# A change to a kernel

A Trainium2 kernel in raw Bass. Each change is traced through the code before it is run; then its result is given, and at the end why.

## The inputs

From the reference program:

~~~python
kernel_name = 'mk_adaln_ffn_d1_seqx_r2_ff45a4'
~~~

The reference program's inputs, by name, type and shape:

~~~text
x: float32 [32, 128, 2048]
cond_128: float32 [32, 128]
fside_S_0: float32 [128]
L0_cond_weight: float32 [128, 32, 9]
L0_cond_c_weight: float32 [128, 128]
L0_ffn_gate: float32 [8, 16]
L0_ffn_kernel: float32 [2048, 2048]
L0_ffn_bias: float32 [2048]
L0_ffn_lora_A: float32 [16, 32, 2048]
L0_ffn_lora_B: float32 [16, 2048, 32]
L0_ffn_lora_A_shared: float32 [32, 2048]
L0_ffn_lora_B_shared: float32 [2048, 32]
~~~

## The kernel

This version passes the check below. Parts that the changes do not touch are left out, as marked.

~~~python
from contextlib import ExitStack
import concourse.bass as bass
from concourse import mybir
F32 = mybir.dt.float32
F32R = mybir.dt.float32r
ALU = mybir.AluOpType
AX_X = mybir.AxisListType.X
P = 128
NS, CH, L = 32, 128, 2048
GR, TAPS = 4, 9
GC = CH // GR
S4 = 4
WIN = 16
HALF = L // 2
NCH = WIN // 2
XW = P + 2
NB, RANK, NL = 8, 32, 16
# ... lines 18 to 20 left out
NP = NS // 2
SLOTS = 11
NU = 7 * NP
QU = 6 * NP
QS = NP // 2
NV = NS
# ... lines 27 to 29 left out
PAIR_AT = {2: (0,), 3: (1,), 4: (2,), 5: (3,), 6: (4,), 8: (5,), 10: (6,), 12: (7,), 13: (8,), 14: (9,)}
PAIR_SPLIT = {5: 0, 7: 1, 9: 2, 11: 3, 12: 4, 13: 5}
# ... lines 32 to 41 stand in the diff
    u: (((u - 1) // 2, (u - 1) % 2),) for u in range(3, 11)}
TAPS_OF = [(2, 1, 1, 0, 12, 0), (5, 0, 2, 0, 4, 12), (3, 2, 1, 0, 12, 4), (1, 0, 1, 4, 12, 0), (4, 3, 1, 0, 8, 8),
           (0, 3, 0, 8, 12, 0)]
GROUPS = (2, 0, 3, 1)
OUTER = (5, 0)
def build(nc, x, cond, conv_bias, conv_w, c_weight, gate, W, ffn_bias, lora_A, lora_B, lora_As, lora_Bs, out):
    def dram(name, shape, dt=F32):
        return nc.dram_tensor(name, shape, dt, kind="Internal").ap()
    ctx_d = dram("ctx_d", (NS, CH))
    mixed_A = dram("mixed_A", (2, P, NB, RK, NCH * R8))
    mixed_B = dram("mixed_B", (NB * R8, RK, L))
    shared_B = dram("shared_B", (RANK, L))
    part_1 = dram("part_1", (NP, P, P))
    part_2 = dram("part_2", (NP, P, P))
    ax_first = dram("ax_first", (NP, P, P))
    axs_2 = dram("axs_2", (NP, P, 2, P))
    axs_d = dram("axs_d", (NP, P, 2, P))
# ... lines 59 to 65 stand in the diff
            return ctx.enter_context(nc.sbuf_tensor(name, shape, dt))
        def sem(name):
            return ctx.enter_context(nc.semaphore(name))
        w_hi = sb("w_hi", [P, SLOTS, HALF], F32R)
        w_lo = sb("w_lo", [P, SLOTS, HALF], F32R)
        y_t = sb("y_t", [P, 2, NCH, 2, P], F32R)
        st = sb("st", [P, 4, HALF])
        g = sb("g", [P, 8, HALF])
        x_raw = sb("x_raw", [P, L])
# ... lines 75 to 82 left out
        as_sb = sb("as_sb", [P, 2, NCH, RANK])
        a_parts = sb("a_parts", [P, NCH, 2 * R2], F32R)
        ident = sb("ident", [P, P])
        ax_tmp = sb("ax_tmp", [P, 2 * P])
        ax = sb("ax", [P, P])
        ax_prev = sb("ax_prev", [P, P])
        ax_diff = sb("ax_diff", [P, P])
        axd_hl = sb("axd_hl", [P, 2, P], F32R)
        ax_hl = sb("ax_hl", [P, 2, 2, P], F32R)
# ... lines 92 to 95 left out
        acc = ctx.enter_context(nc.psum_tensor("acc", [P, 2, 2, 512], F32))
        cps = ctx.enter_context(nc.psum_tensor("cps", [P, 4, 512], F32))
# ... lines 98 to 105 left out
        y_in_buf = [g[:, 2 + b] for b in range(2)]
        xres = [g[:, 4 + b] for b in range(2)]
        stage = [g[:, 6 + b] for b in range(2)]
        u2_buf = [g[:, b] for b in range(2)]
        other = [x_raw[:, b * HALF:(b + 1) * HALF] for b in range(2)]
        a11_buf = [g[:, 2 + b] for b in range(2)]
        s1_buf = g[:, 4]
        s2_buf = b_raw[:]
        ax_ps = cps[:, 2, 0:2 * P]
        ax_words = ax_hl[:].bitcast(F32)
# ... lines 116 to 119 left out
        xq_flat = x_q[:].rearrange("p a b c -> p (a b c)")
        xh_flat, xl_flat = (t[:].rearrange("p a b c -> p (a b c)") for t in (x_hi, x_lo))
        cw_flat = cw[:].rearrange("p a g d m -> p (a g d m)")
        pair_w = [(w_hi[:, k], w_lo[:, k]) for k in (4, 5, 6)] + [
            (xh_flat[:, k * HALF:(k + 1) * HALF], xl_flat[:, k * HALF:(k + 1) * HALF]) for k in range(2)] + [
            (cw_flat[:, 0:HALF], cw_flat[:, HALF:2 * HALF])] + [(w_hi[:, k], w_lo[:, k]) for k in (7, 8, 9, 10, 0, 1, 2, 3)]
# ... lines 126 to 135 stand in the diff
        pass_bank = {EV_P1: cps[:, 0, :], EV_L11: cps[:, 1, :], EV_P6: cps[:, 2, :], EV_P5: cps[:, 3, :],
                     EV_P7: acc[:, 0, 0, :], EV_L22: acc[:, 0, 1, :], EV_L12: acc[:, 1, 0, :], EV_L21: acc[:, 1, 1, :]}
        pass_out = [[g[:, 6], g[:, 0]], [g[:, 7], g[:, 1]]]
# ... lines 139 to 205 left out
        bias_ready = sem("bias_ready")
# ... lines 207 to 217 left out
        form_done = sem("form_done")
# ... lines 219 to 228 left out
        xq_act = sem("xq_act")
        xq_dve = sem("xq_dve")
# ... lines 231 to 236 left out
        yc_out = [sem("yc_out0"), sem("yc_out1")]
        a1_in = [sem("a1_in0"), sem("a1_in1")]
        s1_ready = sem("s1_ready")
        s2_ready = sem("s2_ready")
        other_in = [sem("other_in0"), sem("other_in1")]
        diff_ready = sem("diff_ready")
        s_out = [sem("s_out0"), sem("s_out1")]
        y_in = [sem("y_in0"), sem("y_in1")]
        y_hi_ready = sem("y_hi_ready")
        y_lo_ready = sem("y_lo_ready")
# ... lines 247 to 250 left out
        ax_done = sem("ax_done")
# ... lines 252 to 254 left out
        ax_ready = sem("ax_ready")
# ... lines 256 to 265 left out
        axd_out = sem("axd_out")
        axs_in = [sem("axs_in0"), sem("axs_in1")]
        b_in = sem("b_in")
        bsh_in = sem("bsh_in")
        b_hi_ready = sem("b_hi_ready")
# ... lines 271 to 281 stand in the diff
        evac_dve = sem("evac_dve")
        evac_u = sem("evac_u")
        stage_in = [sem("stage_in0"), sem("stage_in1")]
        stage_out = [sem("stage_out0"), sem("stage_out1")]
        xres_in = [sem("xres_in0"), sem("xres_in1")]
        pre_added = sem("pre_added")
# ... lines 288 to 294 left out
        def has_conv(u):
            return u < NU and u // NP in (0, 2)
# ... lines 297 to 302 left out
        def conv_sample(v):
# ... lines 304 to 311 stand in the diff
            return conv_index(u + 2) if has_conv(u + 2) else None
        def lora_index(u):
            return LORA_PHASES.index(u // NP) * NP + u % NP
# ... lines 315 to 320 left out
        def b_index(u):
            return lora_index(u) // 2
# ... lines 323 to 330 left out
        def _(sp):
# ... lines 332 to 362 left out
            def load_pair(n):
                k = NCH * 6 + n
                i, j = divmod(n, 2)
                sp.wait_ge(w_lo_ready, k - 3)
                sp.wait_ge(form_out, 64 * (NCH + 4))
# ... lines 368 to 380 stand in the diff
                    sp.wait_ge(stage_out[q], 16 * (QU // 2))
                else:
# ... lines 383 to 401 stand in the diff
                f, b = u // NP, u % NP // 2
# ... lines 403 to 408 left out
            def load_y(u):
                f, p, b = u // NP, u % NP, u % 2
                if f == 1:
                    sp.wait_ge(yc_out[1], 16 * (p + 1))
                    if p < 2:
                        sp.wait_ge(form_out, 64 * NCH)
                elif f == 3 and p < 2:
                    sp.wait_ge(s2_ready, NP - 1 + p)
                elif f == 4:
# ... lines 418 to 441 stand in the diff
                if f == 6:
                    sp.wait_ge(u4_out[p % 2], 16 * (p // 2 + 1))
                src = {1: E1_d, 2: E1_d, 3: U2_d, 4: U3_d, 5: U3_d, 6: U4_d}[f]
                sp.dma_start(stage[b], src[p]).then_inc(stage_in[b], 16)
            def load_xres(u):
                f, p, b = u // NP, u % NP, u % 2
                n = lora_index(u)
                if n >= 2:
                    sp.wait_ge(pre_added, n - 1)
# ... lines 451 to 457 left out
            def load_b(u):
                f, b = u // NP, u % NP // 2
                n = b_index(u)
                cols = slice(0, HALF) if f in (1, 4) else slice(HALF, L)
                if n >= 1:
                    sp.wait_ge(b_lo_ready, n)
                if f == 1 and b == 0:
                    sp.wait_ge(bmix_out, 16 * NP)
                    sp.wait_ge(bs_out, 64)
                if f == 4 and b == 0:
                    sp.wait_ge(y_lo_ready, 3 * NP)
                    sp.wait_ge(s_out[1], 16 * NP)
                for rows in (0, R2):
                    sp.dma_start(b_raw[rows:rows + RANK, :], mixed_B.rearrange("(b r) k m -> b k r m", b=NB)[b][:, :, cols]
                                 ).then_inc(b_in, 16)
                if b == 0 and f != 6:
                    for rows in (RANK, R2 + RANK):
                        sp.dma_start(b_raw[rows:rows + RANK, :], shared_B[:, cols]).then_inc(bsh_in, 16)
# ... lines 476 to 542 left out
            for u in range(1, QU):
# ... lines 544 to 547 left out
                if pf == 1:
# ... lines 549 to 561 stand in the diff
                if f in LORA_PHASES:
# ... lines 563 to 565 left out
                if f in (1, 3, 4):
                    n = {1: 0, 3: NP, 4: 2 * NP}[f] + p
                    sp.wait_ge(part_out, 16 * ((NP if f == 4 else 0) + p + 1))
                    if n >= 1:
                        sp.wait_ge(ax_ready, NP + n)
                    sp.dma_start(ax_prev[:], (part_2 if f == 4 else part_1)[p]).then_inc(axp_in, 16)
# ... lines 572 to 645 left out
                    load_t(f + 1, NCH - 1)
# ... lines 647 to 681 stand in the diff
                sp.wait_ge(u4_out[b], 16 * (NP // 2))
        @block.gpsimd
        def _(pool):
# ... lines 685 to 689 left out
            for j in range(NCH):
# ... lines 691 to 695 left out
                for i, quarter in enumerate((B11, B12, B21, B22)):
                    V.dma_start(g[:, 2 + i], quarter[j]).then_inc(form_in, 16)
# ... lines 698 to 703 stand in the diff
                if c >= 1:
                    pool.wait_ge(form_out, 64 * (NCH + c))
                V.dma_start(xq_flat[:, 0:HALF], B22[c]).then_inc(form_in, 16)
                V.dma_start(xq_flat[:, HALF:2 * HALF], B22[c + 4]).then_inc(form_in, 16)
                pool.wait_ge(form_in, 64 * NCH + 32 * (c + 1))
                V.tensor_tensor(b22, b22, b12, ALU.subtract).then_inc(form_done, 1)
                V.tensor_tensor(b12, b12, b11, ALU.subtract).then_inc(form_done, 1)
                pool.wait_ge(form_done, 4 * NCH + 4 * c + 2)
                V.tensor_tensor(b11, b22, b11, ALU.add).then_inc(form_done, 1)
                pool.wait_ge(form_done, 4 * NCH + 4 * c + 3)
                V.tensor_tensor(b21, b21, b11, ALU.subtract).then_inc(form_done, 1)
# ... lines 715 to 740 stand in the diff
            def split_t(f, c):
# ... lines 742 to 747 left out
                A.copy(w_hi[:, k % SLOTS], st[:, k % 4]).then_inc(w_hi_ready, 1)
            def split_pair(n):
# ... lines 750 to 759 left out
                A.copy(pair_w[n][0], st[:, k % 4]).then_inc(w_hi_ready, 1)
            def hi_part(n):
                q, i = divmod(n, 7)
                if n >= YS:
                    act.wait_ge(pass_ev, EVS * ((n - YS) // 7) + EV_OF[(n - YS) % 7])
                elif n == 0:
                    act.wait_ge(conv_done, 4 * NV)
# ... lines 767 to 784 stand in the diff
            def x_rearrange(v):
                act.wait_ge(x_in, 16 * (v + 1))
                x_split_wait(act, v - 1)
                for gr in range(2):
                    for r in range(S4):
                        ins = x_rearrange_one(gr, r)
                ins.then_inc(xq_act, 1)
            def x_split_half(i):
                A.copy(x_hi[:, 2 * i:2 * i + 2], x_q[:, 2 * i:2 * i + 2]).then_inc(x_hi_ready, 1)
# ... lines 794 to 799 left out
            def y_hi(u):
                f, b = u // NP, u % 2
                if u >= 2:
                    act.wait_ge(main_done, u - 1)
                    if in_ax(u - 2):
                        act.wait_ge(ax_done, ax_index(u - 2) + 1)
                if f == 0:
                    act.wait_ge(y_evac, 4 * (u + 1))
                    src = g[:, 0]
                elif f == 2:
# ... lines 810 to 816 stand in the diff
                    src = y_in_buf[b]
                A.copy(y_buf[b][:, :, 0, :], src.rearrange("p (k o) -> p k o", o=P)).then_inc(y_hi_ready, 1)
            def a_split(u):
                f, p = u // NP, u % NP
                a = ax_index(u)
                if a >= 1:
                    act.wait_ge(ax_done, a)
# ... lines 824 to 846 left out
            def rearrange_0(i, rows):
                gr = GROUPS[i]
                for r in rows:
                    ins = A.copy(x_q[r * GC:(r + 1) * GC, gr, :, 1:1 + P],
# ... lines 851 to 1021 left out
            hi_part(0)
            split_pair(6)
            hi_part(1)
            split_pair(7)
            hi_part(2)
            split_pair(8)
            for q in range(QS):
                n = 7 * q
                b_split(QU + 2 * q)
                if q == 0:
# ... lines 1032 to 1038 stand in the diff
                hi_part(n + 5)
                if q == 0:
                    split_pair(12)
# ... lines 1042 to 1051 stand in the diff
            V = nc.vector
            def split_t(f, c):
                k = NCH * f + c
                dve.wait_ge(w_hi_ready, k + 1)
                V.tensor_tensor(w_lo[:, k % SLOTS], st[:, k % 4], w_hi[:, k % SLOTS].bitcast(F32), ALU.subtract
                                ).then_inc(w_lo_ready, 1)
            def split_pair(n):
                k = NCH * 6 + n
                dve.wait_ge(w_hi_ready, k + 1)
# ... lines 1061 to 1073 stand in the diff
                        dve.wait_ge(y_lo_ready, QU + 7 * (q - 1) + 6)
                    V.tensor_tensor(s_one, a21, a22, ALU.add).then_inc(sums_ready, 1)
                    dve.wait_ge(sums_ready, 4 * q + 1)
                    V.tensor_tensor(s_two, s_one, a11, ALU.subtract).then_inc(sums_ready, 1)
                elif which == 1:
                    dve.wait_ge(sums_ready, 4 * q + 2)
                    dve.wait_ge(y_lo_ready, QU + 7 * q + 3)
                    V.tensor_tensor(s_two, a12, s_two, ALU.subtract).then_inc(sums_ready, 1)
# ... lines 1082 to 1106 stand in the diff
                for gr in range(2, GR):
                    x_rearrange_group(gr)
            def x_rearrange_group(gr):
                for r in range(S4):
                    ins = V.tensor_copy(x_q[r * GC:(r + 1) * GC, gr, :, 1:1 + P],
                                        x_raw[gr * GC:(gr + 1) * GC, r:L:S4].rearrange("p (w j) -> p j w", j=S4))
                if gr == GR - 1:
                    ins.then_inc(xq_dve, 1)
# ... lines 1115 to 1149 left out
            def sums(u):
                p = u % NP
                dve.wait_ge(y_evac, 4 * (NP + p + 1))
                if p >= 1:
                    dve.wait_ge(s_out[0], 16 * p)
                else:
                    dve.wait_ge(pre_added, NP - 1)
                V.tensor_tensor(s1_buf, g[:, 1], g[:, 0], ALU.add).then_inc(s1_ready, 1)
                dve.wait_ge(s1_ready, p + 1)
                dve.wait_ge(a1_in[p % 2], 16 * (p // 2 + 1))
                if p >= 1:
                    dve.wait_ge(s_out[1], 16 * p)
# ... lines 1162 to 1183 stand in the diff
                dve.wait_ge(y_hi_ready, u + 1)
                V.tensor_tensor(y_buf[b][:, :, 1, :], src.rearrange("p (k o) -> p k o", o=P),
                                y_buf[b][:, :, 0, :].bitcast(F32), ALU.subtract).then_inc(y_lo_ready, 1)
            def a_split(u):
                f, p = u // NP, u % NP
                if p == 0:
                    dve.wait_ge(as_hi_ready, AX_PHASES.index(f) + 1)
                    V.tensor_tensor(a_parts[:, :, R2 + RANK:2 * R2], as_sb[:, 1 if f in (1, 4) else 0],
                                    a_parts[:, :, RANK:R2].bitcast(F32), ALU.subtract)
# ... lines 1193 to 1221 left out
            def sum_ax(u):
# ... lines 1223 to 1235 left out
                if f == 0:
                    V.tensor_tensor(ax[:], ax_tmp[:, 0:P], ax_tmp[:, P:2 * P], ALU.add).then_inc(ax_ready, 1)
                else:
# ... lines 1239 to 1246 stand in the diff
                    V.tensor_tensor(ax_diff[:], ax_diff[:], ax[:], ALU.subtract).then_inc(axd_ready, 1)
# ... lines 1248 to 1251 left out
            for buf in (ax_prev, ax_diff):
                V.memset(buf[:], 0.0).then_inc(gpair_zero, 1)
# ... lines 1254 to 1267 left out
            def rearrange_0(i, rows):
                gr = GROUPS[i]
                for r in rows:
                    ins = V.tensor_copy(x_q[r * GC:(r + 1) * GC, gr, :, 1:1 + P],
# ... lines 1272 to 1354 left out
            for j in range(2):
                for row in (R2, R2 + RANK):
                    ins = V.tensor_copy(ax_hl[row:row + 1, j, 1, :], ax_tmp[row:row + 1, P:2 * P])
# ... lines 1358 to 1369 left out
            def evac_u4(pu):
                i = pu - 5 * NP
                dve.wait_ge(lora_done, lora_index(pu) + 1)
# ... lines 1373 to 1375 left out
                V.tensor_tensor(u2_buf[pu % 2], acc_flat[pu % 2], u2_buf[pu % 2], ALU.add).then_inc(evac_u, 1)
# ... lines 1377 to 1383 stand in the diff
                if pf in (1, 4):
                    n = final_index(pu)
                    dve.wait_ge(ax_hi_ready, n + 1)
                    V.tensor_tensor(ax_hl[R2:P, pu % 2, 0, :], ax[R2:P, :], ax_hl[R2:P, pu % 2, 0, :].bitcast(F32),
                                    ALU.subtract).then_inc(ax_lo_ready, 1)
                if pf == 4:
                    dve.wait_ge(axd_hi_ready, pu % NP + 1)
                    V.tensor_tensor(axd_hl[R2:P, 0, :], ax_diff[R2:P, :], axd_hl[R2:P, 0, :].bitcast(F32), ALU.subtract
# ... lines 1392 to 1443 left out
                        split_t(f + 1, c)
# ... lines 1445 to 1451 stand in the diff
            pass_sums(0, 1)
            pre_add(QU - 1)
            split_pair(8)
            for q in range(QS):
# ... lines 1456 to 1462 stand in the diff
                    pass_sums(0, 2)
                    split_pair(9)
                lo_part(n + 4)
                if q == 0:
                    split_pair(10)
# ... lines 1468 to 1498 stand in the diff
            def apart(v, i):
                gr = GROUPS[i]
                pe.wait_ge(evac_act if v < NP else evac_dve, v - 2 + i // 2)
                for blk, row, col, k0, k1, t0 in TAPS_OF:
                    if blk in OUTER:
                        n = 0 if t0 == 0 else 256
                        ins = T.matmul(acc[:, (v + 1 + i // 2) % 2, i % 2, n:n + 256], x_hi[:, gr, row, col:col + P],
                                       cw_both[:, :, gr, k0 * GC:k1 * GC], start=True, stop=True)
                ins.then_inc(conv_done, 1)
            def conv(v):
                for i, gr in enumerate(GROUPS):
# ... lines 1510 to 1529 left out
                    n, last = 0, 13 if outer_apart(v) else 17
                    for blk, row, col, k0, k1, t0 in TAPS_OF:
                        for xs, ws in ((x_hi, 0), (x_hi, 1), (x_lo, 0)):
                            if outer_apart(v) and blk in OUTER and xs is x_hi:
                                continue
                            ins = T.matmul(cps[:, gr, t0 * GC:(t0 + k1 - k0) * GC], xs[:, gr, row, col:col + P],
# ... lines 1536 to 1708 left out
            def pass_product(q, i, ev, joined=False):
                n = 7 * q + i
                pe.wait_ge(y_lo_ready, QU + n + 1)
                for c in range(NCH // 2):
# ... lines 1713 to 1716 left out
                    for part, h in ((0, 0), (0, 1), (1, 0)):
                        ins = T.matmul(pass_bank[ev], y_part[n % YS][:, c, part, :], pair_w[k][h][:, cols],
                                       start=(c == 0 and part == 0 and h == 0),
                                       stop=(c == NCH // 2 - 1 and part == 1 and not joined))
                ins.then_inc(pass_ev, 1)
            def pass_lora(q, j, h, ev, alone=False):
                u = QU + 2 * q + j
                pe.wait_ge(b_lo_ready, b_index(u) + 1)
# ... lines 1725 to 1746 stand in the diff
                else:
# ... lines 1748 to 1765 stand in the diff
                if has_conv(u + 1):
# ... lines 1767 to 1770 left out
            for q in range(QS):
# ... lines 1772 to 1788 left out
~~~

## The check

Each version is built for the chip and then run in the instruction-level simulator with its race detector on. The run must end, and the outputs must be finite and agree with the reference within bounds. A version can fail by a data race, a semaphore race, a deadlock, NaN or inf, wrong values, a read of memory that it has not written, or a refusal by the build. The simulator fills memory that was never written with NaN and refuses most reads of bytes that still belong to an earlier tile. The race detector takes semaphore waits and drains, with what follows from them, as order. Queue order serves between TensorE's matmuls and transposes, except in the row-tile case below; on another engine it does not order a compute instruction's write after an earlier compute instruction's read, whatever the distance. It also counts as data races, when nothing orders them, two engines on one PSUM bank and 32-partition quadrant, reads included; two matmuls from different row tiles of one tiling mode into one bank and quadrant; and two Pool instructions in which different Q7 cores both read or both write the same 16 partitions, the cores being counted from each operand's start partition. A wait on an engine's compute instruction covers its earlier compute instructions. Most reads of SBUF or PSUM bytes last written under another tensor's name are refused, padding included.

## Change 1, to the kernel above

~~~diff
--- before.py
+++ after.py
@@ -32,10 +32,12 @@
 EV_P1, EV_P2, EV_P6, EV_L11, EV_P5, EV_P7, EV_L22, EV_P3, EV_L12, EV_P4, EV_L21 = range(1, 12)
 EVS = 11
 EV_OF = (EV_P1, EV_P2, EV_P6, EV_P5, EV_P7, EV_P3, EV_P4)
-SUMS = (("E1", 0, 0), ("U2", 0, 1), ("P5", 0, 1), ("P5", 1, 1), ("U3", 1, 1), ("U3", 1, 0))
-SUMS_E1, SUMS_U2, SUMS_P5, SUMS_P5B, SUMS_U3B, SUMS_U3 = range(1, 7)
-ADDS = ((EV_L11, 0, 0, SUMS_E1), (EV_L22, 1, 1, SUMS_U3B), (EV_L12, 0, 1, SUMS_P5), (EV_L21, 1, 0, SUMS_U3))
+ADD_E1, ADD_U2, ADD_L11, ADD_P5, ADD_P5B, ADD_U3B, ADD_L22, ADD_U3_21, ADD_L12, ADD_L21 = range(1, 11)
+ADDS = (("E1", 0, 0, None), ("U2", 0, 1, None), (EV_L11, 0, 0, ADD_E1), (EV_P5, 0, 1, ADD_U2), (EV_P5, 1, 1, None),
+        ("U3", 1, 1, ADD_P5B), (EV_L22, 1, 1, ADD_U3B), ("U3", 1, 0, None), (EV_L12, 0, 1, ADD_P5),
+        (EV_L21, 1, 0, ADD_U3_21))
 NADD = len(ADDS)
+LAST_ADD = (ADD_L11, ADD_L22, ADD_L12, ADD_L21)
 YS = 5
 STAGE_AT = {2: (0,), 3: (1,), 4: (2, 3), 6: (4,), 9: (5,), 12: (6,)}
 FORM_AT = {u: ((j, 0), (j, 1)) for u, j in ((2, 0), (11, 5), (12, 6), (13, 7))} | {
@@ -59,7 +61,7 @@
     T4_d, T5_d, T6_d, T7_d = (dram(n, (NCH, P, HALF)) for n in ("T4", "T5", "T6", "T7"))
     V4_d, V5_d, V6_d, V7_d = (dram(n, (NCH // 2, P, 512)) for n in ("V4", "V5", "V6", "V7"))
     A11_d, A12_d, A22_d = (dram(n, (NP, P, HALF)) for n in ("A11", "A12", "A22"))
-    A21_d, S1_d, S2_d = (dram(n, (NP, P, HALF)) for n in ("A21", "S1", "S2"))
+    A21_d, S1_d = (dram(n, (NP, P, HALF)) for n in ("A21", "S1"))
     E1_d, U2_d, U3_d, U4_d = (dram(n, (NP, P, HALF)) for n in ("E1", "U2", "U3", "U4"))
     with ExitStack() as ctx:
         def sb(name, shape, dt=F32):
@@ -126,10 +128,12 @@
         y_part = [cw_flat[:, 2 * HALF:3 * HALF].rearrange("p (c h o) -> p c h o", h=2, o=P)] + [
             y_t[:, b, h * 4:(h + 1) * 4] for b in range(2) for h in range(2)]
         s_one, s_two = (xq_flat[:, k * 512:(k + 1) * 512] for k in range(2))
-        pass_sum_buf = {"E1": xq_flat[:, 1024:1536], "U2": xq_flat[:, 1536:2048], "U3": xq_flat[:, 1024:1536],
-                        "P5": as_sb[:].rearrange("p h k r -> p (h k r)")}
-        part_src = [y_in_buf[0][:, 0:512], y_in_buf[0][:, 512:HALF], s_two, s_one, s_one, s_two,
-                    y_in_buf[1][:, 512:HALF]]
+        e1_buf, u2_sum, u3_sum = xq_flat[:, 1024:1536], xq_flat[:, 1536:2048], xq_flat[:, 1024:1536]
+        ap_flat = a_parts[:].rearrange("p c r -> p (c r)")
+        pass_ax = [[ax_hl[:, j] for j in range(2)],
+                   [ap_flat[:, j * 256:(j + 1) * 256].rearrange("p (k o) -> p k o", o=P) for j in range(2)]]
+        pass_y = [y_in_buf, other]
+        part_src = [[y[0][:, 0:512], y[0][:, 512:HALF], s_two, s_one, s_one, s_two, y[1][:, 512:HALF]] for y in pass_y]
         V1, V3 = B22[0:4][:, :, 0:512], B22[4:8][:, :, 512:HALF]
         V2 = B22[4:8][:, :, 0:512]
         PAIR_SRC = [V1, V2, V6_d, V5_d, V7_d, V3, V4_d]
@@ -271,11 +275,10 @@
         b_lo_ready = sem("b_lo_ready")
         sums_ready = sem("sums_ready")
         pass_ev = sem("pass_ev")
+        pass_res = [sem("pass_res0"), sem("pass_res1")]
         pass_copied = sem("pass_copied")
         pass_u = sem("pass_u")
-        pass_summed = sem("pass_summed")
         pass_added = sem("pass_added")
-        pass_pre = sem("pass_pre")
         main_done = sem("main_done")
         lora_done = sem("lora_done")
         evac_act = sem("evac_act")
@@ -304,8 +307,6 @@
             return 2 * (v % NP) + v // NP
         def y_index(u):
             return u - NP if u // NP == 1 else u - 2 * NP
-        def diff_index(u):
-            return (NP if u // NP == 6 else 0) + u % NP
         def next_x(u):
             if u in (2 * NP - 3, 2 * NP - 2):
                 return NP if u == 2 * NP - 3 else None
@@ -368,13 +369,7 @@
                 sp.dma_start(st[:, k % 4].rearrange("p (c m) -> p c m", m=512),
                              PAIR_SRC[i][2 * j:2 * j + 2].rearrange("c p m -> p c m")).then_inc(t_in[k % 4], 16)
             def load_pass_out(q, j):
-                u = QU + 2 * q + j
-                p = u % NP
-                if q == 0:
-                    sp.wait_ge(pre_added, lora_index(u) - 1)
-                else:
-                    sp.wait_ge(pass_pre, 2 * (q - 1) + j + 1)
-                sp.dma_start(xres[j], x[2 * p][:, HALF:L]).then_inc(xres_in[j], 16)
+                p = 2 * q + j
                 if q >= 2:
                     sp.wait_ge(stage_out[j], 16 * (QU // 2) + 32 * (q - 1))
                 elif j == 0:
@@ -383,19 +378,29 @@
                     sp.wait_ge(u4_out[q], 16 * (NP // 2))
                 sp.wait_ge(u4_out[p % 2], 16 * (p // 2 + 1))
                 sp.dma_start(pass_out[q % 2][j], U4_d[p]).then_inc(stage_in[j], 16)
-            def load_pass_y(u):
-                q, j = divmod(u - QU, 2)
-                if j == 0:
-                    sp.wait_ge(sums_ready, 4 * q)
-                    sp.wait_ge(y_lo_ready, QU + 7 * (q - 1) + 2)
-                else:
-                    sp.wait_ge(y_lo_ready, QU + 7 * q)
-                sp.dma_start(y_in_buf[j], A12_d[u % NP]).then_inc(y_in[j], 16)
-                sp.wait_ge(diff_ready, diff_index(u) - 1)
-                sp.dma_start(other[j], S2_d[u % NP]).then_inc(other_in[j], 16)
+            def load_pass_y(q, j):
+                u = QU + 2 * q + j
+                if q == 1:
+                    sp.wait_ge(bias_ready, 2)
+                    sp.wait_ge(diff_ready, NP)
+                else:
+                    sp.wait_ge(y_lo_ready, QU + 7 * (q - 1))
+                    sp.wait_ge(sums_ready, 4 * (q - 1))
+                sp.wait_ge(y_in[j], 16 * (y_index(u) // 2))
+                sp.dma_start(pass_y[q % 2][j], A12_d[u % NP]).then_inc(y_in[j], 16)
+            def load_pass_ax(q, j):
+                if q == 0:
+                    sp.wait_ge(lora_done, lora_index(QU + j) - 1)
+                elif q == 1:
+                    sp.wait_ge(ax_done, 4 * NP)
+                else:
+                    sp.wait_ge(pass_ev, EVS * (q - 2) + (EV_L12, EV_L21)[j])
+                sp.wait_ge(axd_out, 16 * NP)
+                sp.wait_ge(axs_in[j], 16 * ((QU + 2 * q - 5 * NP) // 2))
+                sp.dma_start(pass_ax[q % 2][j].bitcast(F32), axs_d[2 * q + j]).then_inc(axs_in[j], 16)
             def store_pass(q, n):
-                j, h = ADDS[n][1:3]
-                sp.wait_ge(pass_added, NADD * q + n + 1)
+                j, h = ((0, 0), (1, 1), (0, 1), (1, 0))[n]
+                sp.wait_ge(pass_added, NADD * q + LAST_ADD[n])
                 sp.dma_start(out[2 * (2 * q + j)][:, HALF + h * 512:HALF + (h + 1) * 512],
                              pass_out[q % 2][j][:, h * 512:(h + 1) * 512]).then_inc(stage_out[j], 16)
             def load_a(u):
@@ -418,24 +423,21 @@
                     sp.wait_ge(yc_out[1], 16 * (NP + p + 1))
                 elif f == 5:
                     sp.wait_ge(s_out[0], 16 * (p + 1))
+                elif f == 6:
+                    sp.wait_ge(s_out[1], 16 * NP)
                 if u - 2 >= NP and (f != 3 or p >= 2):
                     sp.wait_ge(y_lo_ready, u - 1)
                 src = {1: A12_d, 3: A11_d, 4: A22_d, 5: S1_d, 6: A12_d}[f]
                 sp.dma_start(y_in_buf[b], src[p]).then_inc(y_in[b], 16)
             def load_other(u):
-                f, p, b = u // NP, u % NP, u % 2
-                if f == 3:
-                    sp.wait_ge(yc_out[0], 16 * (NP + p + 1))
-                    if p < 2:
-                        sp.wait_ge(xq_act, NV - 1)
-                        sp.wait_ge(xq_dve, NV - 1)
-                else:
-                    sp.wait_ge(s_out[1], 16 * NP)
-                    if p < 2:
-                        sp.wait_ge(bias_ready, 2)
-                if diff_index(u) >= 2:
-                    sp.wait_ge(diff_ready, diff_index(u) - 1)
-                sp.dma_start(other[b], (A21_d if f == 3 else S2_d)[p]).then_inc(other_in[b], 16)
+                p, b = u % NP, u % 2
+                sp.wait_ge(yc_out[0], 16 * (NP + p + 1))
+                if p < 2:
+                    sp.wait_ge(xq_act, NV - 1)
+                    sp.wait_ge(xq_dve, NV - 1)
+                else:
+                    sp.wait_ge(diff_ready, p - 1)
+                sp.dma_start(other[b], A21_d[p]).then_inc(other_in[b], 16)
             def load_stage(u):
                 f, p, b = u // NP, u % NP, u % 2
                 sp.wait_ge(stage_out[b], 16 * (u // 2))
@@ -549,13 +551,12 @@
                     sp.wait_ge(ax_ready, ax_index(pu) + 1)
                     sp.dma_start(ax_first[pu % NP], ax[:]).then_inc(ax1_out, 16)
                 if f == 2:
-                    for i, (ready, buf, dst) in enumerate(((s1_ready, s1_buf, S1_d), (s2_ready, s2_buf, S2_d))):
-                        sp.wait_ge(ready, p + 1)
-                        sp.dma_start(dst[p], buf).then_inc(s_out[i], 16)
+                    sp.wait_ge(s1_ready, p + 1)
+                    sp.dma_start(S1_d[p], s1_buf).then_inc(s_out[0], 16)
                 for w in {3 * NP - 2: (), 3 * NP - 1: (3 * NP, 3 * NP + 1)}.get(u, (u + 2,)):
                     if w < NU and w // NP in (1, 3, 4, 5, 6):
                         load_y(w)
-                    if w < NU and w // NP in (3, 6):
+                    if w < NU and w // NP == 3:
                         load_other(w)
                 if f in (2, 3):
                     load_stage(u)
@@ -647,35 +648,30 @@
             load_b(QU)
             for j in range(2):
                 load_pair(10 + j)
-                load_pass_out(0, j)
+                load_pass_ax(0, j)
+            load_pass_out(0, 0)
+            load_pass_out(0, 1)
             for q in range(QS):
-                u = QU + 2 * q
                 if q >= 1:
+                    store_pass(q - 1, 2)
                     store_pass(q - 1, 3)
                 if q + 1 < QS:
-                    load_pass_y(u + 2)
-                for j in range(2):
-                    if q == 0:
-                        sp.wait_ge(lora_done, lora_index(u + j) - 1)
-                    else:
-                        sp.wait_ge(pass_ev, EVS * (q - 1) + (EV_L12, EV_L21)[j])
-                    sp.wait_ge(axd_out, 16 * NP)
-                    sp.dma_start(ax_words[:, j], axs_d[(u + j) % NP]).then_inc(axs_in[j], 16)
+                    for j in range(2):
+                        load_pass_y(q + 1, j)
+                        load_pass_ax(q + 1, j)
                 if q == 0:
-                    for n in (12, 13):
-                        load_pair(n)
+                    load_pair(12)
+                    load_pair(13)
                     sp.wait_ge(evac_u, NP)
                     sp.dma_start(U4_d[NP - 1], u2_buf[1]).then_inc(u4_out[1], 16)
                     store_stage(QU - 1)
                 if q + 1 < QS:
+                    load_b(QU + 2 * q + 2)
                     for j in range(2):
                         load_pass_out(q + 1, j)
-                    load_pass_y(u + 3)
                 store_pass(q, 0)
-                if q + 1 < QS:
-                    load_b(u + 2)
                 store_pass(q, 1)
-                store_pass(q, 2)
+            store_pass(QS - 1, 2)
             store_pass(QS - 1, 3)
             for b in range(2):
                 sp.wait_ge(stage_out[b], 16 * (QU // 2) + 32 * QS)
@@ -698,6 +694,10 @@
                 for i, (buf, dst) in enumerate(((5, T7_d), (3, T5_d), (2, T6_d), (4, T4_d))):
                     pool.wait_ge(form_done, 4 * j + i + 1)
                     V.dma_start(dst[j], g[:, buf]).then_inc(form_out, 16)
+            pool.wait_ge(y_lo_ready, 2 * NP)
+            for p in range(NP):
+                pool.wait_ge(s2_ready, p + 1)
+                V.dma_start(A12_d[p], s2_buf, accum_op=ALU.add).then_inc(s_out[1], 16)
             b11, b12, b21, b22 = (xq_flat[:, k * 512:(k + 1) * 512] for k in range(4))
             pool.wait_ge(x_lo_ready, 2 * (NV - 1))
             for c in range(NCH // 2):
@@ -715,26 +715,13 @@
                 pool.wait_ge(form_done, 4 * NCH + 4 * c + 4)
                 for src, dst in ((b22, V7_d), (b12, V5_d), (b11, V6_d), (b21, V4_d)):
                     V.dma_start(dst[c], src).then_inc(form_out, 16)
-            def pass_residual(q):
+            for q in range(QS):
                 for j in range(2):
-                    pool.wait_ge(stage_in[j], 16 * ((QU + 2 * q + j - NP) // 2 + 1))
-                    pool.wait_ge(xres_in[j], 16 * (lora_index(QU + 2 * q + j) // 2 + 1))
-                    V.tensor_tensor(pass_out[q % 2][j], pass_out[q % 2][j], xres[j], ALU.add).then_inc(pass_pre, 1)
-            pass_residual(0)
-            for q in range(QS):
-                for n, (what, j, h) in enumerate(SUMS):
-                    half = pass_out[q % 2][j][:, h * 512:(h + 1) * 512]
-                    if what in ("E1", "P5"):
-                        pool.wait_ge(pass_copied, 2 * q + (1 if what == "E1" else 2))
-                    else:
-                        pool.wait_ge(pass_u, 2 * q + (1 if what == "U2" else 2))
-                    if n == 0:
-                        pool.wait_ge(pass_pre, 2 * q + 2)
-                    else:
-                        pool.wait_ge(pass_summed, len(SUMS) * q + n)
-                    V.tensor_tensor(half, half, pass_sum_buf[what], ALU.add).then_inc(pass_summed, 1)
-                if q + 1 < QS:
-                    pass_residual(q + 1)
+                    u = QU + 2 * q + j
+                    pool.wait_ge(stage_in[j], 16 * ((u - NP) // 2 + 1))
+                    if q >= 1:
+                        pool.wait_ge(pass_added, NADD * (q - 1) + (ADD_E1, ADD_P5B)[j])
+                    V.dma_start(pass_out[q % 2][j], x[2 * (2 * q + j)][:, HALF:L], accum_op=ALU.add).then_inc(pass_res[j], 16)
         @block.scalar
         def _(act):
             A = nc.scalar
@@ -767,18 +754,17 @@
                 else:
                     act.wait_ge(main_done, QU - 1 if n < 3 else QU)
                 if i in (0, 1, 6):
-                    act.wait_ge(diff_ready, NP + 2 * q + (2 if i == 6 else 1))
+                    act.wait_ge(y_in[i // 6], 16 * (y_index(QU + 2 * q) // 2 + 1))
                 else:
                     act.wait_ge(sums_ready, 4 * q + {2: 2, 3: 1, 5: 3, 4: 4}[i])
-                A.copy(y_part[n % YS][:, :, 0, :], part_src[i].rearrange("p (k o) -> p k o", o=P)).then_inc(y_hi_ready, 1)
-            def pass_copy(q, what):
-                ev = EV_P1 if what == "E1" else EV_P5
-                act.wait_ge(pass_ev, EVS * q + ev)
+                A.copy(y_part[n % YS][:, :, 0, :], part_src[q % 2][i].rearrange("p (k o) -> p k o", o=P)).then_inc(y_hi_ready, 1)
+            def pass_copy(q):
+                act.wait_ge(pass_ev, EVS * q + EV_P1)
                 if q >= 1:
-                    act.wait_ge(pass_summed, len(SUMS) * (q - 1) + (SUMS_U3 if what == "E1" else SUMS_P5B))
-                elif what == "E1":
+                    act.wait_ge(pass_added, NADD * (q - 1) + ADD_U3_21)
+                else:
                     act.wait_ge(form_out, 64 * (NCH + 4))
-                A.copy(pass_sum_buf[what], pass_bank[ev]).then_inc(pass_copied, 1)
+                A.copy(e1_buf, pass_bank[EV_P1]).then_inc(pass_copied, 1)
             def x_rearrange_one(gr, r):
                 return A.copy(x_q[r * GC:(r + 1) * GC, gr, :, 1:1 + P],
                               x_raw[gr * GC:(gr + 1) * GC, r:L:S4].rearrange("p (w j) -> p j w", j=S4))
@@ -810,7 +796,7 @@
                     act.wait_ge(s2_ready, u % NP + 1)
                     src = s2_buf
                 elif f in (3, 6):
-                    act.wait_ge(diff_ready, diff_index(u) + 1)
+                    act.wait_ge(diff_ready, u % NP + 1)
                     src = y_in_buf[b]
                 else:
                     act.wait_ge(y_in[b], 16 * (y_index(u) // 2 + 1))
@@ -1032,7 +1018,7 @@
                     hi_part(3)
                     split_pair(9)
                 hi_part(n + 4)
-                pass_copy(q, "E1")
+                pass_copy(q)
                 if q == 0:
                     split_pair(10)
                     split_pair(11)
@@ -1042,10 +1028,7 @@
                     split_pair(13)
                 hi_part(n + 6)
                 if q + 1 < QS:
-                    hi_part(n + 7)
-                pass_copy(q, "P5")
-                if q + 1 < QS:
-                    for i in range(8, 11):
+                    for i in range(7, 11):
                         hi_part(n + i)
         @block.vector
         def _(dve):
@@ -1061,13 +1044,14 @@
                 V.tensor_tensor(pair_w[n][1], st[:, k % 4], pair_w[n][0].bitcast(F32), ALU.subtract).then_inc(w_lo_ready, 1)
             def lo_part(n):
                 dve.wait_ge(y_hi_ready, QU + n + 1)
-                V.tensor_tensor(y_part[n % YS][:, :, 1, :], part_src[n % 7].rearrange("p (k o) -> p k o", o=P),
+                V.tensor_tensor(y_part[n % YS][:, :, 1, :], part_src[n // 7 % 2][n % 7].rearrange("p (k o) -> p k o", o=P),
                                 y_part[n % YS][:, :, 0, :].bitcast(F32), ALU.subtract).then_inc(y_lo_ready, 1)
             def pass_sums(q, which):
-                a11, a12 = y_in_buf[0][:, 0:512], y_in_buf[0][:, 512:HALF]
-                a21, a22 = y_in_buf[1][:, 0:512], y_in_buf[1][:, 512:HALF]
+                a11, a12 = pass_y[q % 2][0][:, 0:512], pass_y[q % 2][0][:, 512:HALF]
+                a21, a22 = pass_y[q % 2][1][:, 0:512], pass_y[q % 2][1][:, 512:HALF]
                 if which == 0:
-                    dve.wait_ge(diff_ready, NP + 2 * q + 2)
+                    for j in range(2):
+                        dve.wait_ge(y_in[j], 16 * (y_index(QU + 2 * q) // 2 + 1))
                     if q == 0:
                         dve.wait_ge(form_out, 64 * (NCH + 4))
                     else:
@@ -1082,25 +1066,35 @@
                 else:
                     dve.wait_ge(y_lo_ready, QU + 7 * q + 4)
                     V.tensor_tensor(s_one, a11, a21, ALU.subtract).then_inc(sums_ready, 1)
-            def pass_us(q, what):
-                if what == "U2":
-                    dve.wait_ge(pass_ev, EVS * q + EV_P6)
-                    dve.wait_ge(pass_copied, 2 * q + 1)
-                    if q >= 1:
-                        dve.wait_ge(pass_summed, len(SUMS) * (q - 1) + SUMS_U2)
-                        dve.wait_ge(pass_u, 2 * q)
-                    V.tensor_tensor(pass_sum_buf["U2"], pass_bank[EV_P6], pass_sum_buf["E1"], ALU.add).then_inc(pass_u, 1)
-                else:
-                    dve.wait_ge(pass_ev, EVS * q + EV_P7)
-                    dve.wait_ge(pass_u, 2 * q + 1)
-                    dve.wait_ge(pass_summed, len(SUMS) * q + SUMS_E1)
-                    V.tensor_tensor(pass_sum_buf["U3"], pass_bank[EV_P7], pass_sum_buf["U2"], ALU.add).then_inc(pass_u, 1)
+            def pass_u2(q):
+                dve.wait_ge(pass_ev, EVS * q + EV_P6)
+                dve.wait_ge(pass_copied, q + 1)
+                if q >= 1:
+                    dve.wait_ge(pass_u, 2 * q)
+                    dve.wait_ge(pass_added, NADD * (q - 1) + ADD_U2)
+                V.tensor_tensor(u2_sum, pass_bank[EV_P6], e1_buf, ALU.add).then_inc(pass_u, 1)
+            def pass_u3(q):
+                dve.wait_ge(pass_ev, EVS * q + EV_P7)
+                dve.wait_ge(pass_u, 2 * q + 1)
+                dve.wait_ge(pass_added, NADD * q + ADD_E1)
+                V.tensor_tensor(u3_sum, pass_bank[EV_P7], u2_sum, ALU.add).then_inc(pass_u, 1)
             def pass_add(q, n):
-                ev, j, h, last = ADDS[n]
-                dve.wait_ge(pass_ev, EVS * q + ev)
-                dve.wait_ge(pass_summed, len(SUMS) * q + last)
+                what, j, h, before = ADDS[n - 1]
                 half = pass_out[q % 2][j][:, h * 512:(h + 1) * 512]
-                V.tensor_tensor(half, pass_bank[ev], half, ALU.add).then_inc(pass_added, 1)
+                if before is None:
+                    dve.wait_ge(pass_res[j], 16 * (q + 1))
+                else:
+                    dve.wait_ge(pass_added, NADD * q + before)
+                if what == "E1":
+                    dve.wait_ge(pass_copied, q + 1)
+                    src = e1_buf
+                elif what in ("U2", "U3"):
+                    dve.wait_ge(pass_u, 2 * q + (1 if what == "U2" else 2))
+                    src = u2_sum if what == "U2" else u3_sum
+                else:
+                    dve.wait_ge(pass_ev, EVS * q + what)
+                    src = pass_bank[what]
+                V.tensor_tensor(half, src, half, ALU.add).then_inc(pass_added, 1)
             def x_rearrange(v):
                 dve.wait_ge(x_in, 16 * (v + 1))
                 x_split_wait(dve, v - 1)
@@ -1162,22 +1156,22 @@
                     dve.wait_ge(y_lo_ready, u)
                 else:
                     dve.wait_ge(b_lo_ready, NP // 2)
-                V.tensor_tensor(s2_buf, s1_buf, a11_buf[p % 2], ALU.subtract).then_inc(s2_ready, 1)
+                V.tensor_tensor(s2_buf, a11_buf[p % 2], s1_buf, ALU.subtract).then_inc(s2_ready, 1)
             def difference(u):
                 b = u % 2
                 dve.wait_ge(y_in[b], 16 * (y_index(u) // 2 + 1))
-                dve.wait_ge(other_in[b], 16 * (diff_index(u) // 2 + 1))
-                V.tensor_tensor(y_in_buf[b], y_in_buf[b], other[b], ALU.subtract).then_inc(diff_ready, 1)
+                dve.wait_ge(other_in[b], 16 * (u % NP // 2 + 1))
+                V.tensor_tensor(y_in_buf[b], other[b], y_in_buf[b], ALU.subtract).then_inc(diff_ready, 1)
             def form(j, half):
                 if half == 0:
                     dve.wait_ge(form_in, 64 * (j + 1))
-                    V.tensor_tensor(g[:, 5], g[:, 5], g[:, 3], ALU.subtract).then_inc(form_done, 1)
+                    V.tensor_tensor(g[:, 5], g[:, 3], g[:, 5], ALU.subtract).then_inc(form_done, 1)
                     V.tensor_tensor(g[:, 3], g[:, 3], g[:, 2], ALU.subtract).then_inc(form_done, 1)
                 else:
                     dve.wait_ge(form_done, 4 * j + 2)
-                    V.tensor_tensor(g[:, 2], g[:, 5], g[:, 2], ALU.add).then_inc(form_done, 1)
+                    V.tensor_tensor(g[:, 2], g[:, 5], g[:, 2], ALU.subtract).then_inc(form_done, 1)
                     dve.wait_ge(form_done, 4 * j + 3)
-                    V.tensor_tensor(g[:, 4], g[:, 4], g[:, 2], ALU.subtract).then_inc(form_done, 1)
+                    V.tensor_tensor(g[:, 4], g[:, 4], g[:, 2], ALU.add).then_inc(form_done, 1)
             def y_lo(u):
                 f, b = u // NP, u % 2
                 src = g[:, 0] if f == 0 else s2_buf if f == 2 else y_in_buf[b]
@@ -1239,8 +1233,7 @@
                     V.tensor_tensor(ax_tmp[:, 0:P], ax_tmp[:, 0:P], ax_tmp[:, P:2 * P], ALU.add).then_inc(ax_sum, 1)
                     dve.wait_ge(ax_sum, a - NP + 1)
                     dve.wait_ge(axp_in, 16 * (a - NP + 1))
-                    V.tensor_tensor(ax[:], ax_prev[:], ax_tmp[:, 0:P], ALU.subtract if f == 3 else ALU.add
-                                    ).then_inc(ax_ready, 1)
+                    V.tensor_tensor(ax[:], ax_prev[:], ax_tmp[:, 0:P], ALU.add).then_inc(ax_ready, 1)
                 if f == 4:
                     dve.wait_ge(ax_ready, a + 1)
                     dve.wait_ge(ax1_in, 16 * (p + 1))
@@ -1377,7 +1370,7 @@
             for u in range(1, QU):
                 f, p = u // NP, u % NP
                 pu, pf = u - 1, (u - 1) // NP
-                if u + 1 < NU and (u + 1) // NP in (3, 6):
+                if (u + 1) // NP == 3:
                     difference(u + 1)
                 if pf in (2, 3):
                     evac(pu)
@@ -1445,7 +1438,6 @@
             lo_part(0)
             split_pair(6)
             lo_part(1)
-            difference(QU + 1)
             pass_sums(0, 0)
             split_pair(7)
             lo_part(2)
@@ -1456,7 +1448,7 @@
                 n, u = 7 * q, QU + 2 * q
                 more = q + 1 < QS
                 if q >= 1:
-                    pass_add(q - 1, 3)
+                    pass_add(q - 1, ADD_L21)
                 b_split(u)
                 if q == 0:
                     lo_part(3)
@@ -1468,31 +1460,36 @@
                     split_pair(11)
                     evac_u4(QU - 1)
                 lo_part(n + 5)
+                pass_add(q, ADD_E1)
                 if q == 0:
                     split_pair(12)
                     split_pair(13)
                 lo_part(n + 6)
                 if more:
-                    difference(u + 2)
-                pass_us(q, "U2")
+                    pass_sums(q + 1, 0)
+                pass_u2(q)
                 if q == 0:
                     evac(QU - 1)
-                pass_add(q, 0)
+                pass_add(q, ADD_U2)
+                pass_add(q, ADD_L11)
                 if more:
                     lo_part(n + 7)
+                pass_add(q, ADD_P5)
+                pass_add(q, ADD_P5B)
+                if more:
                     lo_part(n + 8)
-                    difference(u + 3)
-                pass_us(q, "U3")
+                pass_u3(q)
+                pass_add(q, ADD_U3B)
+                pass_add(q, ADD_L22)
                 if more:
-                    pass_sums(q + 1, 0)
                     lo_part(n + 9)
                     pass_sums(q + 1, 1)
-                pass_add(q, 1)
+                pass_add(q, ADD_U3_21)
                 if more:
                     lo_part(n + 10)
                     pass_sums(q + 1, 2)
-                pass_add(q, 2)
-            pass_add(QS - 1, 3)
+                pass_add(q, ADD_L12)
+            pass_add(QS - 1, ADD_L21)
         @block.tensor
         def _(pe):
             T = nc.tensor
@@ -1725,22 +1722,23 @@
                 pe.wait_ge(bias_ready, 2)
                 pe.wait_ge(axs_in[j], 16 * ((u - 5 * NP) // 2 + 1))
                 for part, moving in ((0, b_hi), (1, b_two)):
-                    ins = T.matmul(pass_bank[ev], ax_hl[:, j, part, :], moving[:, h * 512:(h + 1) * 512],
+                    ins = T.matmul(pass_bank[ev], pass_ax[q % 2][j][:, part, :], moving[:, h * 512:(h + 1) * 512],
                                    start=(alone and part == 0), stop=(part == 1))
                 ins.then_inc(pass_ev, 1)
+            def bank_out(q, n):
+                if q >= 1:
+                    pe.wait_ge(pass_added, NADD * (q - 1) + n)
             def one_pass(q):
                 if q >= 1:
-                    pe.wait_ge(pass_copied, 2 * (q - 1) + 1)
+                    pe.wait_ge(pass_copied, q)
                 pass_product(q, 0, EV_P1)
-                if q >= 1:
-                    pe.wait_ge(pass_added, NADD * (q - 1) + 1)
+                bank_out(q, ADD_L11)
                 pass_product(q, 1, EV_L11, joined=True)
                 if q >= 1:
                     pe.wait_ge(pass_u, 2 * (q - 1) + 1)
                 pass_product(q, 2, EV_P6)
                 pass_lora(q, 0, 0, EV_L11)
-                if q >= 1:
-                    pe.wait_ge(pass_copied, 2 * (q - 1) + 2)
+                bank_out(q, ADD_P5B)
                 pass_product(q, 3, EV_P5)
                 if q >= 1:
                     pe.wait_ge(pass_u, 2 * (q - 1) + 2)
@@ -1748,18 +1746,15 @@
                     pe.wait_ge(evac_dve, QU - NP - 1)
                     pe.wait_ge(evac_u, NP - 1)
                 pass_product(q, 4, EV_P7)
-                if q >= 1:
-                    pe.wait_ge(pass_added, NADD * (q - 1) + 2)
+                bank_out(q, ADD_L22)
                 pass_lora(q, 1, 1, EV_L22, alone=True)
-                if q >= 1:
-                    pe.wait_ge(pass_added, NADD * (q - 1) + 3)
-                else:
+                bank_out(q, ADD_L12)
+                if q == 0:
                     pe.wait_ge(evac_dve, QU - NP)
                     pe.wait_ge(evac_u, NP)
                 pass_product(q, 5, EV_L12, joined=True)
                 pass_lora(q, 0, 1, EV_L12)
-                if q >= 1:
-                    pe.wait_ge(pass_added, NADD * q)
+                bank_out(q, ADD_L21)
                 pass_product(q, 6, EV_L21, joined=True)
                 pass_lora(q, 1, 0, EV_L21)
             for u in range(1, QU):
~~~

### Trace

1. Hunks in order.
- ADDS grows to ten entries per pass and LAST_ADD is new. SUMS is dropped.
- S2_d is dropped. `pass_sum_buf` becomes `e1_buf`, `u2_sum`, `u3_sum`. `pass_ax` alternates `ax_hl` with `a_parts`, and `pass_y` alternates `y_in_buf` with `other`.
- `pass_res` is added. `pass_summed`, `pass_pre` and `diff_index` go.
- SP: `load_pass_out` loses its `pre_added`/`pass_pre` waits and its `xres` load. `load_pass_y` is rewritten, `load_pass_ax` is new and `store_pass` is re-indexed. `load_y` f=6 waits on `s_out[1]`, `load_other` serves f=3 only, the S2 store goes, and the pass loop is reordered.
- Pool: an accumulating DMA adds `s2_buf` into `A12_d`, and residual DMAs accumulate x into `pass_out`.
- ACT: `hi_part` waits on `y_in`, and one `pass_copy` remains.
- DVE: signs flip in `sums`, `difference`, `form` and `sum_ax`. `pass_add` does every DVE addition into `pass_out`.
- PE: `bank_out` replaces the bank waits, and `pass_ax` is the stationary operand.

2. Do the sign flips agree? The old S2 was S1-A11 and the new one is A11-S1. Old T6 was B22-B12+B11; the new one is (B12-B22)-B11, its negative. T7 flips along with the phase 3 difference, now A21-A11. T4 was B21-T6 and is now B21+(-T6), the same value. In `sum_ax`, f=3 was A11-(A11-A21) and is now A11+(A21-A11). The values hold. The pass operand A12-S2 equals A12+(A11-S1), which the accumulate into `A12_d` leaves.

3. Is the `A12_d` accumulate ordered? Pool waits `y_lo_ready >= 2*NP`, which is 32. By then every phase 1 load has been split, and through `y_in` the SP wait on `yc_out[1]` is covered too. `s2_buf` is rewritten only after `s_out[1] >= 16*p`, so one such DMA is in flight at a time. `load_y` f=6 waits for 256 and `load_b` f=4 waits for the same count. The Trainium skill's DMA page places accumulate on the GpSimd queue, and that is the queue used. These places are sound.

4. `pass_y`: q=1 goes to `other`, after `diff_ready` 16 and `bias_ready` 2. q=2 goes to `y_in_buf`, after `y_lo_ready` 96+7 and `sums_ready` 4, so all of pass 0's readers are finished. An added `y_in[j] >= 16*(y_index(u)//2)` makes the previous load land before the next is issued on the same semaphore.

5. `pass_ax`: q=1 uses columns 0..511 of `a_parts`, after `ax_done` 64, the four ax phases. q>=2 waits for EV_L12 or EV_L21 of pass q-2. Again `axs_in[j]` is awaited at the previous total, for q=1 at 16*9. There is no overlap on that semaphore.

6. PE banks and sum buffers: `bank_out(q, ADD_L11)` waits for the add that reads that bank, and P5 waits for ADD_P5B. `e1_buf` is rewritten after ADD_U3_21, the last read of the shared U3 buffer. `u3_sum` over E1 waits for ADD_E1 and, through `pass_u` 2q+1, for U2's read. `u2_sum` waits for `pass_u` 2q and ADD_U2. All are covered.

7. `pass_res[j]`: Pool issues pass q's DMA after ADD_E1 or ADD_P5B of pass q-1. Those adds waited for `pass_res[j]` of q-1, directly at those entries. So successive increments on this semaphore are ordered.

8. `stage_in[j]`: is it given the same care? `load_pass_out` increments it, and Pool waits `stage_in[j] >= 16*((u - NP)//2 + 1)`. With QU=96 and NP=16, pass 0 j=1 has u=97, so the wait is 16*41 = 656. Pass 1 j=1 raises the count to 672. The deleted line `sp.wait_ge(pass_pre, 2*(q-1)+j+1)` had held back the pass 1 load until Pool had consumed the pass 0 load. The question is whether some other SP wait does that now.

9. SP by hand, from `load_pass_out(0, 1)` (U4_d[1] into g[:, 0]) to `load_pass_out(1, 1)` (U4_d[3] into g[:, 1]):
- `load_pass_y(1, j)`: `bias_ready`, `diff_ready`, `y_in`.
- `load_pass_ax(1, j)`: `ax_done`, `axd_out`, `axs_in`.
- `load_pair(12)` and `(13)`: `w_lo_ready` 57 and 58, `form_out`.
- `evac_u` NP, then the U4 store, then `store_stage(QU - 1)`, whose body is left out but which follows `evac(QU - 1)` if it waits for its data.
- `load_b(QU + 2)`: `b_lo_ready`.
- `load_pass_out(1, 0)`: `stage_out[1]` 768, `u4_out[0]` 32. `load_pass_out(1, 1)`: `u4_out[1]` 128 and 32.

10. Does `evac(QU - 1)` carry the order indirectly? On DVE it comes after `pass_add(0, ADD_E1)`, which waits for `pass_res[0]`, hence for `stage_in[0]` of pass 0. That rescues j=0 for pass 1. For j=1 the first wait on `pass_res[1]` is ADD_P5B, which stands after `evac(QU - 1)` in DVE's order. None of the PE events that DVE needs before it depend on `pass_res[1]`, as `bank_out` waits only for q>=1. So j=1 has no closing wait.

11. A middle trip, q=1, `load_pass_out(2, j)`: it waits for `stage_out[j]` 768+32, the pass 0 stores, and nothing about pass 1's load. The earlier `store_pass(0, 3)` is a pass 0 wait, `load_pass_y(2)` waits for `y_lo_ready` 103, and `load_b` for a B split. Pass 1's `stage_in` is again not known to have landed, now for both j.

12. Consequence: two SP DMAs may be in flight on one semaphore while Pool waits for the lower total. The Trainium skill's DMA page says completion is not FIFO per issuing engine and that early completions of a later DMA can fill the count. Pool's wait can then be met by mixed increments, and its accumulate may read `pass_out[0][1]` before U4 lands. `pre_added` was also dropped for pass 0, so the same doubt exists against the QU-1 stage load, but its waiter is in left-out lines.

13. Deadlock: SP waits for `lora_done` before `load_pass_out(0, .)`, and the first pass result add on DVE comes after `evac_u4(QU - 1)`, so no cycle appears. The stores wait for adds 3, 7, 9 and 10, the last write of each half.

14. Forecast: the arithmetic and buffer reuse hold. The unordered increments of `stage_in[1]` for pass 1, and of both semaphores from pass 2 on, exist by program structure, whatever the timing. The expected first report is a semaphore race at Pool's `stage_in` wait; the possible data race on `pass_out` ranks behind it.

Verdict before the run: it fails with a semaphore race (chance of passing: 10 in 100).

### Result

The version passed the check. It also gave the right result on a Trainium2 chip.

## Why change 1 passed

A near version failed with a semaphore race:

~~~text
SemaphoreRace: Pool (I-2354) increments semaphore 228:pass_res1 from 16 to 32 and is not ordered after DVE (I-7736)'s wait for it >= 16, which can be met by Pool (I-2350) (incremented it to 16) and also by this update: on hardware the wait may pass after either.
~~~

From that version to this one:

~~~diff
--- before.py
+++ after.py
@@ -720,4 +720,6 @@
                     u = QU + 2 * q + j
                     pool.wait_ge(stage_in[j], 16 * ((u - NP) // 2 + 1))
+                    if q >= 1:
+                        pool.wait_ge(pass_added, NADD * (q - 1) + (ADD_E1, ADD_P5B)[j])
                     V.dma_start(pass_out[q % 2][j], x[2 * (2 * q + j)][:, HALF:L], accum_op=ALU.add).then_inc(pass_res[j], 16)
         @block.scalar
~~~

The tightest new place is Pool's residual DMA, which raises `pass_res[j]` once per pass while DVE waits on it. Without the two added lines, pass 1's DMA for `j = 1` waits only for `stage_in[1]`, and nothing there shows that DVE has passed its wait for 16 or that the increment which that wait counts has landed. That is the message: `pass_res1` goes from 16 to 32, unordered after the wait for `>= 16`. `pass_added >= NADD * (q - 1) + (ADD_E1, ADD_P5B)[j]` closes it. For `q = 1, j = 1` the count is 5, and entry 5 first waits for `pass_res[1] >= 16`, so the earlier increment has landed.

`stage_in` is held by SP's own stores. `load_pass_out(1, 0)` waits for `stage_out[1] >= 768`, reached by `store_stage(QU - 1)`, issued after `load_pass_out(0, 1)`. Pass 2 waits for 800, reached by pass 0's stores, issued after pass 1's loads. What decides is that SP waits for the full count of a store issued after the load on the same queue, over the same SDMA engines, and that count covers the load. The Trainium skill's DMA page likely supports this on the chip too: semaphore writes are strongly ordered on each SDMA engine, and these 128-partition copies use all 16. The chip run agreed.

The trace in hindsight. Step 10's "So j=1 has no closing wait" is false, and step 11's "nothing about pass 1's load" likewise. Step 9 had listed "`stage_out[1]` 768, `u4_out[0]` 32" without asking where SP issued the store that reaches 768. It follows `load_pass_out(0, 1)` on the same queue and uses the same SDMA engines, so its full count covers that load. For pass 2, `store_pass(0, 0)` and its fellows follow `load_pass_out(1, j)` in the SP loop, so 800 covers those loads.

Step 12 used the page's "not FIFO" warning, whose case is a later DMA with k = 1 after one with k = 16. The page's other warning, that a later DMA's early completions can fill the count, holds for two DMAs in flight on one semaphore, also with k = 16. What step 12 missed is that the two loads are not in flight together: SP waits for the full count of a store issued after the first load before it issues the second. Step 14's claim that unordered increments of `stage_in` "exist by program structure" is false for the same reason. The passing version therefore has no fault at `stage_in`.

Step 7 is right about the line that closes `pass_res`, but it does not mention that entries 2 and 8 also wait on `pass_res`. They are safe because the earlier increment has landed by then.

To carry over. When a change removes a wait between two DMAs that raise one semaphore, check whether the issuing queue, before it issues the second, waits for the full count of the first or of a DMA issued after the first on the same queue, where that DMA and the first both use all 16 SDMA engines. If no such wait exists and a consumer waits for the first one's count alone, as for `pass_res[1]` in the near version, the second DMA needs some other order, after the consumer's wait or after the increment that this wait counts.
